# A change to a kernel

A Trainium2 kernel in Tile for eight cores. Each change is traced through the code before it is run; then its result is given, and at the end why.

## The inputs

From the reference program:

~~~python
kernel_name = 'mk_flamingo_gated_d1_seqx_r4_343800'
~~~

The reference program's inputs, by name, type and shape, before any split over the cores:

~~~text
x: bfloat16 [4, 1024, 256]
ctx_1024: bfloat16 [4, 77, 256]
g_xattn: bfloat16 [1]
g_ffn: bfloat16 [1]
L0_xattn_Wq: bfloat16 [256, 256]
L0_xattn_Wk: bfloat16 [256, 256]
L0_xattn_Wv: bfloat16 [256, 256]
L0_xattn_Wo: bfloat16 [256, 256]
L0_xattn_bq: bfloat16 [256]
L0_xattn_bk: bfloat16 [256]
L0_xattn_bv: bfloat16 [256]
L0_xattn_bo: bfloat16 [256]
L0_ffn_Wg: bfloat16 [256, 8]
L0_ffn_W1: bfloat16 [8, 256, 512]
L0_ffn_W2: bfloat16 [8, 512, 256]
~~~

## The kernel

This version passes the check below.

~~~python
from concourse import bass, mybir
import concourse.tile as tile
from concourse.libnrt import PhysicalAddress, get_dma_mask_from_physical, logical_to_physical_core_id
F32 = mybir.dt.float32
BF = mybir.dt.bfloat16
ACT = mybir.ActivationFunctionType
ALU = mybir.AluOpType
AX = mybir.AxisListType
D = 256
NH = 16
C = 77
E = 8
H = 512
NT = 4
TA = 116
def input_shard_spec():
    return {
        "x": (("core_a", "core_b"), "hbm", None),
        "ctx_1024": (("core_a", "core_b"), None, None),
    }
def kernel(tc, ins, outs):
    nc = tc.nc
    V, S, G, T, SP = nc.vector, nc.scalar, nc.gpsimd, nc.tensor, nc.sync
    out = outs[0]
    with (
        tc.sbuf_pool(name="const", bufs=1) as cp,
        tc.sbuf_pool(name="attn", bufs=NT) as ap,
        tc.sbuf_pool(name="moe", bufs=4) as mp_,
        tc.tile_pool(name="dram", bufs=NT, space=bass.MemoryType.DRAM) as dp,
        tc.psum_pool(name="psA", bufs=2) as psA,
        tc.psum_pool(name="psB", bufs=2) as psB,
        tc.psum_pool(name="psH", bufs=3) as psH,
        tc.psum_pool(name="psY", bufs=1) as psY,
    ):
        xv = ins["x"][0].rearrange("(p i) d -> p i d", i=NT)
        xin = cp.tile([128, NT, D], BF, name="xin")
        ctx = cp.tile([128, D], BF, name="ctx")
        wq = cp.tile([128, 2, 288], BF, name="wq")
        wk = cp.tile([128, 2, 288], BF, name="wk")
        wv = cp.tile([128, 2, D], BF, name="wv")
        wo = cp.tile([128, 2, D], BF, name="wo")
        wg = cp.tile([128, 2, E], BF, name="wg")
        rows = cp.tile([1, 3, 288], BF, name="rows")
        gin = cp.tile([128, 2], BF, name="gin")
        bob = cp.tile([128, D], BF, name="bob")
        def kpd(nm):
            return ins[nm].rearrange("(k p) d -> p k d", p=128)
        def row(nm):
            return ins[nm].rearrange("(o d) -> o d", o=1)
        SP.dma_start(out=xin[:, 0], in_=xv[:, 0])
        S.dma_start(out=ctx[:C, :], in_=ins["ctx_1024"][0])
        SP.dma_start(out=wk[:, :, 0:D], in_=kpd("L0_xattn_Wk"))
        S.dma_start(out=rows[:, 1, 0:D], in_=row("L0_xattn_bk"))
        SP.dma_start(out=wq[:, :, 0:D], in_=kpd("L0_xattn_Wq"))
        S.dma_start(out=rows[:, 0, 0:D], in_=row("L0_xattn_bq"))
        S.preload_act_table_set("natural_log_exp_and_others")
        SP.dma_start(out=xin[:, 1:NT], in_=xv[:, 1:NT])
        SP.dma_start(out=rows[:, 2, 0:D], in_=row("L0_xattn_bv"))
        SP.dma_start(out=wo[:], in_=kpd("L0_xattn_Wo"))
        SP.dma_start(out=wg[:], in_=kpd("L0_ffn_Wg"))
        w1 = []
        w2 = []
        for e in range(E):
            a = cp.tile([128, 2, H], BF, name=f"w1_{e}")
            SP.dma_start(out=a[:], in_=ins["L0_ffn_W1"][e].rearrange("(k p) h -> p k h", p=128))
            b = cp.tile([128, 4, D], BF, name=f"w2_{e}")
            SP.dma_start(out=b[:], in_=ins["L0_ffn_W2"][e].rearrange("(k p) d -> p k d", p=128))
            w1.append(a)
            w2.append(b)
        ident = cp.tile([128, 128], BF, name="ident")
        V.memset(ident[:], 1.0)
        G.affine_select(ident[:], ident[:], pattern=[[-1, 128]], compare_op=ALU.is_equal, fill=0.0, base=0, channel_multiplier=1)
        maskk = cp.tile([128, 6], F32, name="maskk")
        V.memset(maskk[:], 0.25)
        G.affine_select(maskk[:], maskk[:], pattern=[[-16, 6]], compare_op=ALU.is_ge, fill=0.0, base=0, channel_multiplier=1)
        G.affine_select(maskk[:], maskk[:], pattern=[[16, 6]], compare_op=ALU.is_ge, fill=0.0, base=15, channel_multiplier=-1)
        kbd = cp.tile([128, 3, 464], BF, name="kbd")
        V.memset(kbd[96:128], -1.0)
        V.memset(kbd[:, :, 462:464], 0.0)
        G.dma_start(out=wv[:], in_=kpd("L0_xattn_Wv"))
        for g in range(3):
            G.affine_select(
                kbd[96:102, g, 0:462].rearrange("p (h c) -> p h c", c=C), kbd[96:102, g, 0:462].rearrange("p (h c) -> p h c", c=C),
                pattern=[[-1, 6], [0, C]], compare_op=ALU.is_equal, fill=0.0, base=0, channel_multiplier=1,
            )
        ma = cp.tile([128, 2], F32, name="ma")
        mb = cp.tile([128, 2], F32, name="mb")
        for t, lo, hi in ((ma, C, TA), (mb, 2 * C - TA, 3 * C - TA)):
            V.memset(t[:], 1.0)
            G.affine_select(t[:, 0:1], t[:, 0:1], pattern=[[0, 1]], compare_op=ALU.is_ge, fill=0.0, base=lo - 1, channel_multiplier=-1)
            G.affine_select(t[:, 1:2], t[:, 1:2], pattern=[[0, 1]], compare_op=ALU.is_ge, fill=0.0, base=-lo, channel_multiplier=1)
            G.affine_select(t[:, 1:2], t[:, 1:2], pattern=[[0, 1]], compare_op=ALU.is_ge, fill=0.0, base=hi - 1, channel_multiplier=-1)
        G.dma_start(out=bob[:], in_=row("L0_xattn_bo").broadcast_to([128, D]))
        G.dma_start(out=gin[:, 0:1], in_=row("g_xattn").broadcast_to([128, 1]))
        G.dma_start(out=gin[:, 1:2], in_=row("g_ffn").broadcast_to([128, 1]))
        V.memset(wk[:, :, D:288], 0.0)
        V.memset(wq[:, :, D:288], 0.0)
        V.memset(rows[:, :, D:288], 0.0)
        ones1 = cp.tile([1, 128], BF, name="ones1")
        V.memset(ones1[:], 1.0)
        epst = cp.tile([128, 1], F32, name="epst")
        V.memset(epst[:], 1e-5)
        mpad = cp.tile([128, NT, 3, 102], BF, name="mpad")
        V.memset(mpad[:], 0.0)
        iot8 = cp.tile([128, E], F32, name="iot8")
        G.iota(iot8[:], pattern=[[1, E]], base=0, channel_multiplier=0, allow_small_or_imprecise_dtypes=True)
        qt = cp.tile([128, 3, 512], BF, name="qt")
        is0 = SP.partition_id() == 0
        cps = psB.tile([128, 2, 128], BF, name="cps", tag="b")
        for k in range(2):
            T.transpose(cps[:, k, 0:C], ctx[:C, k * 128:(k + 1) * 128], ident[:C, :C])
        ctxt = cp.tile([128, 2, 3, C], BF, name="ctxt")
        V.tensor_copy(ctxt[:, 0], cps[:, 0, 0:C].unsqueeze(1).broadcast_to([128, 3, C]))
        V.tensor_copy(ctxt[:, 1], cps[:, 1, 0:C].unsqueeze(1).broadcast_to([128, 3, C]))
        kps = psA.tile([128, 3, C], F32, name="kps", tag="a")
        bqc = psB.tile([128, 3], F32, name="bqc", tag="b")
        for g in range(3):
            for k in range(2):
                T.matmul(kps[0:96, g, :], lhsT=wk[:, k, 96 * g:96 * g + 96], rhs=ctxt[:, k, 0, :], start=k == 0, stop=False)
            T.matmul(kps[0:96, g, :], lhsT=rows[:, 1, 96 * g:96 * g + 96], rhs=ones1[:, 0:C], start=False, stop=True)
            T.matmul(bqc[0:96, g:g + 1], lhsT=rows[:, 0, 96 * g:96 * g + 96], rhs=ones1[:, 0:1], start=True, stop=True)
        bq = cp.tile([128, 3], F32, name="bq")
        S.copy(bq[0:96], bqc[0:96])
        for g in range(3):
            V.tensor_tensor(
                kbd[0:96, g, 0:462].rearrange("p (h c) -> p h c", c=C),
                kps[0:96, g].unsqueeze(1).broadcast_to([96, 6, C]),
                maskk[0:96].unsqueeze(2).broadcast_to([96, 6, C]),
                op=ALU.mult,
            )
        va = cp.tile([128, 5, 2, 17], BF, name="va")
        vbb = cp.tile([128, 5, 2, 17], BF, name="vbb")
        vc = cp.tile([128, 17], BF, name="vc")
        def values():
            for t, off, n, m, h0 in ((va, 0, TA, ma, 0), (vbb, TA, 3 * C - TA, mb, 1)):
                G.memset(t[:], 0.0)
                ps = psA.tile([128, D], F32, name="vps", tag="a")
                for k in range(2):
                    T.matmul(ps[0:n], lhsT=ctxt[:, k].rearrange("p r c -> p (r c)")[:, off:off + n], rhs=wv[:, k], start=k == 0, stop=False)
                T.matmul(ps[0:n], lhsT=ones1[:, 0:n], rhs=rows[:, 2, 0:D], start=False, stop=True)
                for hl in range(2):
                    src = ps[0:n, 0:240].rearrange("p (j h x) -> p j h x", h=3, x=16)[:, :, h0 + hl, :]
                    S.activation(t[0:n, :, hl, 0:16], src, ACT.Copy, scale=m[0:n, hl:hl + 1])
                G.tensor_copy(t[:, :, :, 16], m[:].unsqueeze(1).broadcast_to([128, 5, 2]))
                if h0 == 0:
                    G.memset(vc[:], 0.0)
                    S.activation(vc[0:n, 0:16], ps[0:n, 240:256], ACT.Copy, scale=m[0:n, 0:1])
                    G.tensor_copy(vc[:, 16:17], m[:, 0:1])
        tg = cp.tile([128, 2], F32, name="tg")
        tga, tgf = tg[:, 0:1], tg[:, 1:2]
        xb = cp.tile([128, NT, D], F32, name="xb")
        def gates():
            G.tensor_scalar(tg[:], gin[:], 2.0, 80.0, op0=ALU.mult, op1=ALU.min)
            S.activation(tg[:], tg[:], ACT.Exp)
            V.tensor_scalar(tg[:], tg[:], 1.0, None, op0=ALU.add)
            V.reciprocal(tg[:], tg[:])
            V.tensor_scalar(tg[:], tg[:], -2.0, 1.0, op0=ALU.mult, op1=ALU.add)
            bog = cp.tile([128, D], F32, name="bog")
            G.tensor_scalar(bog[:], bob[:], tga, 0.0, op0=ALU.mult, op1=ALU.add)
            for i in range(NT):
                G.tensor_tensor(xb[:, i], xin[:, i], bog[:], op=ALU.add)
        ob = cp.tile([128, NT, D], BF, name="ob")
        every = cp.tile([128, NT, 8, D], BF, name="every")
        outv = out[:, :, :].flatten().rearrange("(r p i d) -> p i r d", r=8, p=128, i=NT)
        def norm(dst, src, which):
            st = ap.tile([128, 6], F32, name="st" + which)
            V.bn_stats(st[:], src)
            mv = ap.tile([128, 2], F32, name="mv" + which)
            V.bn_aggr(mv[:], st[:])
            rs = ap.tile([128, 1], F32, name="rs" + which)
            S.activation(rs[:], mv[:, 1:2], ACT.Ln, bias=epst[:])
            S.activation(rs[:], rs[:], ACT.Exp, scale=-0.5)
            V.tensor_scalar(dst, src, mv[:, 0:1], rs[:], op0=ALU.subtract, op1=ALU.mult)
        x2s, xts, cws, bcs = {}, {}, {}, {}
        def attn(i):
            tsl = slice(i * 128, (i + 1) * 128)
            xn = ap.tile([128, D], BF, name="xn")
            norm(xn[:], xin[:, i], "a")
            yield
            tp = psB.tile([128, 2, 128], BF, name="tp", tag="b")
            for k in range(2):
                T.transpose(tp[:, k], xn[:, k * 128:(k + 1) * 128], ident[:])
            xt = ap.tile([128, 2, 128], BF, name="xt")
            S.copy(xt[:], tp[:])
            qp = psB.tile([128, 3, 128], F32, name="qp", tag="b")
            for g in range(3):
                for k in range(2):
                    T.matmul(qp[0:96, g], lhsT=wq[:, k, 96 * g:96 * g + 96], rhs=xt[:, k], start=k == 0, stop=k == 1)
            V.tensor_tensor(qt[0:96, :, tsl], qp[0:96], bq[0:96].unsqueeze(2).broadcast_to([96, 3, 128]), op=ALU.add)
            yield
            for g in range(3):
                sp = psA.tile([128, 512], F32, name="sp", tag="a")
                nh = 6 if g < 2 else 4
                T.matmul(sp[:, 0:nh * C], lhsT=qt[0:96, g, tsl], rhs=kbd[0:96, g, 0:nh * C], start=True, stop=True)
                V.tensor_reduce(mpad[:, i, g, 96:96 + nh], sp[:, 0:nh * C].rearrange("p (h c) -> p h c", c=C), axis=AX.X, op=ALU.max)
            yield
            mp = psB.tile([128, 3, 128], BF, name="mp", tag="b")
            for g in range(3):
                T.transpose(mp[0:102, g], mpad[:, i, g, :], ident[:])
            V.tensor_copy(qt[96:102, :, tsl], mp[96:102])
            ex = ap.tile([128, 11, 128], BF, name="ex")
            for b in range(3):
                n = 4 if b < 2 else 3
                sp = psA.tile([128, 4, 128], F32, name="spt", tag="a")
                for j in range(n):
                    t = 4 * b + j
                    g = t // 4
                    off = (t % 4 // 2) * 3 * C + (t % 2) * TA
                    T.matmul(sp[0:TA, j], lhsT=kbd[0:102, g, off:off + TA], rhs=qt[0:102, g, tsl], start=True, stop=True)
                S.activation(ex[0:TA, 4 * b:4 * b + n], sp[0:TA, 0:n], ACT.Exp)
            yield
            av = psB.tile([128, NH, 17], F32, name="av", tag="b")
            avf = av[:].rearrange("p h x -> p (h x)")
            for j in range(5):
                T.matmul(avf[:, 51 * j:51 * j + 34], lhsT=ex[0:TA, 2 * j], rhs=va[0:TA, j].rearrange("p h x -> p (h x)"), start=j == 0, stop=False, skip_group_check=True)
                T.matmul(avf[:, 51 * j + 17:51 * j + 51], lhsT=ex[0:TA, 2 * j + 1], rhs=vbb[0:TA, j].rearrange("p h x -> p (h x)"), start=False, stop=False, skip_group_check=True)
            T.matmul(avf[:, 255:272], lhsT=ex[0:TA, 10], rhs=vc[0:TA], start=False, stop=True, skip_group_check=True)
            rd = ap.tile([128, NH], F32, name="rd")
            V.reciprocal(rd[:], av[:, :, 16])
            o = ap.tile([128, NH, 16], BF, name="o")
            V.tensor_tensor(o[:], av[:, :, 0:16], rd[:].unsqueeze(2).broadcast_to([128, NH, 16]), op=ALU.mult)
            yield
            tp = psB.tile([128, 2, 128], BF, name="tp", tag="b")
            of = o[:].rearrange("p h x -> p (h x)")
            for k in range(2):
                T.transpose(tp[:, k], of[:, k * 128:(k + 1) * 128], ident[:])
            ot = ap.tile([128, 2, 128], BF, name="ot")
            S.copy(ot[:], tp[:])
            wps = psB.tile([128, D], F32, name="wps", tag="b")
            for k in range(2):
                T.matmul(wps[:], lhsT=ot[:, k], rhs=wo[:, k], start=k == 0, stop=k == 1)
            x2 = ap.tile([128, D], F32, name="x2")
            V.scalar_tensor_tensor(x2[:], wps[:], tga, xb[:, i], op0=ALU.mult, op1=ALU.add)
            yield
            xn2 = ap.tile([128, D], BF, name="xn2")
            norm(xn2[:], x2[:], "b")
            yield
            tp = psB.tile([128, 2, 128], BF, name="tp", tag="b")
            for k in range(2):
                T.transpose(tp[:, k], xn2[:, k * 128:(k + 1) * 128], ident[:])
            xt2 = ap.tile([128, 2, 128], BF, name="xt2")
            S.copy(xt2[:], tp[:])
            x2s[i], xts[i] = x2, xt2
            lp = psB.tile([128, E], F32, name="lp", tag="b")
            for k in range(2):
                T.matmul(lp[:], lhsT=xt2[:, k], rhs=wg[:, k], start=k == 0, stop=k == 1)
            lg = ap.tile([128, E], F32, name="lg")
            V.tensor_copy(lg[:], lp[:])
            yield
            m8 = ap.tile([128, 8], F32, name="m8")
            V.max(out=m8[:], in_=lg[:])
            ix = ap.tile([128, 8], mybir.dt.uint32, name="ix")
            V.max_index(out=ix[:], in_max=m8[:], in_values=lg[:])
            ixf = ap.tile([128, 2], F32, name="ixf")
            V.tensor_copy(ixf[:], ix[:, 0:2])
            nm = ap.tile([128, 1], F32, name="nm")
            V.tensor_scalar(nm[:], m8[:, 0:1], -1.0, None, op0=ALU.mult)
            ee = ap.tile([128, 8], F32, name="ee")
            ss = ap.tile([128, 1], F32, name="ss")
            S.activation(ee[:], m8[:], ACT.Exp, bias=nm[:], accum_out=ss[:])
            dn = ap.tile([128, 1], F32, name="dn")
            V.tensor_scalar(dn[:], ss[:], 1e-8, ee[:, 0:1], op0=ALU.mult, op1=ALU.add)
            V.tensor_tensor(dn[:], dn[:], ee[:, 1:2], op=ALU.add)
            w12 = ap.tile([128, 2], F32, name="w12")
            if i == 0:
                V.reciprocal(dn[:], dn[:])
                V.tensor_scalar(w12[:], ee[:, 0:2], dn[:], tgf, op0=ALU.mult, op1=ALU.mult)
            else:
                ld = ap.tile([128, 1], F32, name="ld")
                S.activation(ld[:], dn[:], ACT.Ln)
                V.tensor_scalar(ld[:], ld[:], m8[:, 0:1], -0.5, op0=ALU.add, op1=ALU.mult)
                S.activation(w12[:], m8[:, 0:2], ACT.Exp, bias=ld[:], scale=0.5)
            cw = ap.tile([128, E], F32 if i == 0 else BF, name="cw0" if i == 0 else "cw")
            c2 = ap.tile([128, E], F32, name="c2")
            c1 = ap.tile([128, E], F32, name="c1")
            V.tensor_scalar(c2[:], iot8[:], ixf[:, 1:2], w12[:, 1:2], op0=ALU.is_equal, op1=ALU.mult)
            V.tensor_scalar(c1[:], iot8[:], ixf[:, 0:1], w12[:, 0:1], op0=ALU.is_equal, op1=ALU.mult)
            V.tensor_tensor(cw[:], c1[:], c2[:], op=ALU.add)
            cws[i] = cw
            if i:
                ds = dp.tile([E, 128], BF, name="ds")
                SP.dma_start(out=ds[:].rearrange("e p -> p e"), in_=cw[:], allow_slow_non_contiguous=True)
                bc = ap.tile([128, E, 128], BF, name="bc")
                SP.dma_start(out=bc[:].rearrange("p e t -> p (e t)"), in_=ds[:].rearrange("e t -> (e t)").unsqueeze(0).broadcast_to([128, E * 128]))
                bcs[i] = bc
        units = {}
        def front(u):
            i, e = divmod(u, E)
            if i == 0:
                src = xts[i][:]
            else:
                if e % 2 == 0:
                    xs = mp_.tile([128, 2, 2, 128], BF, name="xs")
                    G.tensor_tensor(
                        xs[:], xts[i][:].unsqueeze(1).broadcast_to([128, 2, 2, 128]),
                        bcs[i][:, e:e + 2].unsqueeze(2).broadcast_to([128, 2, 2, 128]), op=ALU.mult,
                    )
                    units["xs"] = xs
                src = units["xs"][:, e % 2]
            hp = psH.tile([128, 4, 128], F32, name="hp")
            for h in range(4):
                for k in range(2):
                    T.matmul(hp[:, h], lhsT=w1[e][:, k, h * 128:(h + 1) * 128], rhs=src[:, k], start=k == 0, stop=k == 1)
            r = mp_.tile([128, 4, 128], BF, name="r")
            S.activation(r[:], hp[:], ACT.Relu)
            r2 = mp_.tile([128, 4, 128], BF, name="r2")
            V.tensor_tensor(r2[:], r[:], r[:], op=ALU.mult)
            units[u] = r2
        def back(u):
            i, e = divmod(u, E)
            r2 = units.pop(u)
            if i == 0 or e == 0:
                units["yp"] = psY.tile([128, D], F32, name="yp")
            yp = units["yp"]
            for h in range(4):
                T.matmul(yp[:], lhsT=r2[:, h], rhs=w2[e][:, h], start=h == 0 and (i == 0 or e == 0), stop=h == 3 and (i == 0 or e == E - 1))
            x2 = x2s[i]
            if i == 0:
                dst = ob[:, i] if e == E - 1 else x2[:]
                V.scalar_tensor_tensor(dst, yp[:], cws[i][:, e:e + 1], x2[:], op0=ALU.mult, op1=ALU.add)
            elif e == E - 1:
                V.scalar_tensor_tensor(ob[:, i], yp[:], tgf, x2[:], op0=ALU.mult, op1=ALU.add)
            if e == E - 1:
                send(i)
        with tc.collective(replica_groups=[list(range(8))], shared_outs=[every[:]], sems=NT) as cc:
            def send(i):
                for arm in tc.SwitchCoreId([mybir.EngineType.Pool], n=256):
                    me = int(arm) % 128
                    rank = arm.logical % 8
                    first = arm.logical - rank
                    def phys(r):
                        return logical_to_physical_core_id(first + r, arm.node_id_4, trn_type="TRN2")
                    if rank:
                        dst = PhysicalAddress.from_phys(phys(0), node_id=arm.node_id_4)
                        cc.remote_dma(
                            every[:, i, rank],
                            ob[:, i],
                            remote_sem=cc.sems[i],
                            pid=dst.pnc,
                            routing_id=dst.rid,
                            dma_engine_mask=get_dma_mask_from_physical(me, phys(0)),
                        )
                    else:
                        if i == 0:
                            cc.wait_entry_barrier(synchronizes=[every[:, i, 1:8]])
                        n = sum(get_dma_mask_from_physical(phys(r), me).bit_count() for r in range(1, 8))
                        cc.wait_inc(cc.sems[i], n, acquire=[every[:, i, 1:8]])
            def store(i):
                SP.dma_start(out=outv[:, i, 1:8], in_=every[:, i, 1:8], cond=is0, bounds_check="skip_entire_dma")
                S.dma_start(out=outv[:, i, 0], in_=ob[:, i])
            gens = [attn(i) for i in range(NT)]
            def step(i, n=1):
                for _ in range(n):
                    next(gens[i], None)
            step(0, 2)
            values()
            step(0, 1)
            gates()
            step(1, 2)
            step(0, 1)
            step(1, 1)
            step(0, 1)
            step(2, 1)
            step(0, 1)
            step(1, 1)
            step(0, 1)
            step(2, 1)
            step(0, 1)
            step(1, 1)
            LAG = 2
            sched = {0: [(0, 1), (2, 1)], 1: [(1, 1)], 2: [(3, 1), (1, 1)], 3: [(2, 1), (1, 1)], 4: [(1, 1), (3, 1)], 5: [(2, 1)], 6: [(2, 1)], 7: [(3, 1)],
                     8: [(2, 1)], 9: [(2, 1)], 10: [(2, 1), (3, 1)], 11: [(2, 1)], 12: [(3, 1)], 13: [(3, 1)], 14: [(3, 1)], 15: [(3, 1)], 16: [(3, 1)], 17: [(3, 1)], 18: [(3, 1)]}
            for u in range(NT * E + LAG):
                if u < NT * E:
                    if u % E == 0:
                        while u // E not in xts or (u and u // E not in bcs):
                            step(u // E)
                    front(u)
                if u >= LAG:
                    back(u - LAG)
                for i, n in sched.get(u, ()):
                    step(i, n)
            for i in range(NT):
                store(i)
~~~

## The check

Each version is built for the chip and then run in the instruction-level simulator with its race detector on. The run must end, and the outputs must be finite and agree with the reference within bounds. A version can fail by a data race, a semaphore race, a deadlock, NaN or inf, wrong values, a read of memory that it has not written, or a refusal by the build. The simulator fills memory that was never written with NaN and refuses most reads of bytes that still belong to an earlier tile. Tile gives a tile its slot at its first write; tiles of one tag take their slots in the order in which the code first writes them, while other ready work may be reordered; a deadlock over slots is found when the kernel is built.

## Change 1, to the kernel above

~~~diff
--- before.py
+++ after.py
@@ -26,6 +26,7 @@
         tc.sbuf_pool(name="const", bufs=1) as cp,
         tc.sbuf_pool(name="attn", bufs=NT) as ap,
         tc.sbuf_pool(name="moe", bufs=4) as mp_,
+        tc.sbuf_pool(name="scaled", bufs=8) as xp,
         tc.tile_pool(name="dram", bufs=NT, space=bass.MemoryType.DRAM) as dp,
         tc.psum_pool(name="psA", bufs=2) as psA,
         tc.psum_pool(name="psB", bufs=2) as psB,
@@ -40,22 +41,30 @@
         wv = cp.tile([128, 2, D], BF, name="wv")
         wo = cp.tile([128, 2, D], BF, name="wo")
         wg = cp.tile([128, 2, E], BF, name="wg")
-        rows = cp.tile([1, 3, 288], BF, name="rows")
+        rows = cp.tile([128, 4, 288], BF, name="rows")
+        ones = cp.tile([128, 128], BF, name="ones")
         gin = cp.tile([128, 2], BF, name="gin")
-        bob = cp.tile([128, D], BF, name="bob")
         def kpd(nm):
             return ins[nm].rearrange("(k p) d -> p k d", p=128)
         def row(nm):
             return ins[nm].rearrange("(o d) -> o d", o=1)
+        S.preload_act_table_set("natural_log_exp_and_others")
+        V.memset(ones[:], 1.0)
+        V.memset(rows[:], 0.0)
+        V.memset(wk[:, :, D:288], 0.0)
+        V.memset(wq[:, :, D:288], 0.0)
         SP.dma_start(out=xin[:, 0], in_=xv[:, 0])
         S.dma_start(out=ctx[:C, :], in_=ins["ctx_1024"][0])
         SP.dma_start(out=wk[:, :, 0:D], in_=kpd("L0_xattn_Wk"))
-        S.dma_start(out=rows[:, 1, 0:D], in_=row("L0_xattn_bk"))
+        S.dma_start(out=rows[0:1, 1, 0:D], in_=row("L0_xattn_bk"))
         SP.dma_start(out=wq[:, :, 0:D], in_=kpd("L0_xattn_Wq"))
-        S.dma_start(out=rows[:, 0, 0:D], in_=row("L0_xattn_bq"))
-        S.preload_act_table_set("natural_log_exp_and_others")
+        S.dma_start(out=rows[0:1, 0, 0:D], in_=row("L0_xattn_bq"))
         SP.dma_start(out=xin[:, 1:NT], in_=xv[:, 1:NT])
-        SP.dma_start(out=rows[:, 2, 0:D], in_=row("L0_xattn_bv"))
+        SP.dma_start(out=wv[:], in_=kpd("L0_xattn_Wv"))
+        SP.dma_start(out=rows[0:1, 2, 0:D], in_=row("L0_xattn_bv"))
+        SP.dma_start(out=rows[0:1, 3, 0:D], in_=row("L0_xattn_bo"))
+        SP.dma_start(out=gin[:, 0:1], in_=row("g_xattn").broadcast_to([128, 1]))
+        SP.dma_start(out=gin[:, 1:2], in_=row("g_ffn").broadcast_to([128, 1]))
         SP.dma_start(out=wo[:], in_=kpd("L0_xattn_Wo"))
         SP.dma_start(out=wg[:], in_=kpd("L0_ffn_Wg"))
         w1 = []
@@ -68,138 +77,154 @@
             w1.append(a)
             w2.append(b)
         ident = cp.tile([128, 128], BF, name="ident")
-        V.memset(ident[:], 1.0)
-        G.affine_select(ident[:], ident[:], pattern=[[-1, 128]], compare_op=ALU.is_equal, fill=0.0, base=0, channel_multiplier=1)
-        maskk = cp.tile([128, 6], F32, name="maskk")
-        V.memset(maskk[:], 0.25)
-        G.affine_select(maskk[:], maskk[:], pattern=[[-16, 6]], compare_op=ALU.is_ge, fill=0.0, base=0, channel_multiplier=1)
-        G.affine_select(maskk[:], maskk[:], pattern=[[16, 6]], compare_op=ALU.is_ge, fill=0.0, base=15, channel_multiplier=-1)
+        G.affine_select(ident[:], ones[:], pattern=[[-1, 128]], compare_op=ALU.is_equal, fill=0.0, base=0, channel_multiplier=1)
+        maskk = cp.tile([128, 6, C], BF, name="maskk")
+        quart = cp.tile([128, 1], BF, name="quart")
+        neg = cp.tile([128, 1], BF, name="neg")
+        V.memset(quart[:], 0.25)
+        V.memset(neg[:], -1.0)
+        G.affine_select(maskk[0:96], quart[0:96].unsqueeze(2).broadcast_to([96, 6, C]), pattern=[[-16, 6], [0, C]], compare_op=ALU.is_ge, fill=0.0, base=0, channel_multiplier=1)
+        G.affine_select(maskk[0:96], maskk[0:96], pattern=[[16, 6], [0, C]], compare_op=ALU.is_ge, fill=0.0, base=15, channel_multiplier=-1)
         kbd = cp.tile([128, 3, 464], BF, name="kbd")
-        V.memset(kbd[96:128], -1.0)
-        V.memset(kbd[:, :, 462:464], 0.0)
-        G.dma_start(out=wv[:], in_=kpd("L0_xattn_Wv"))
-        for g in range(3):
-            G.affine_select(
-                kbd[96:102, g, 0:462].rearrange("p (h c) -> p h c", c=C), kbd[96:102, g, 0:462].rearrange("p (h c) -> p h c", c=C),
-                pattern=[[-1, 6], [0, C]], compare_op=ALU.is_equal, fill=0.0, base=0, channel_multiplier=1,
-            )
+        V.memset(kbd[:, 2, 4 * C:464], 0.0)
+        V.memset(kbd[:, 0:2, 6 * C:464], 0.0)
+        mpad = cp.tile([128, NT, 3, 102], BF, name="mpad")
+        V.memset(mpad[:], 0.0)
+        epst = cp.tile([128, 1], F32, name="epst")
+        V.memset(epst[:], 1e-5)
+        iot8 = cp.tile([128, E], F32, name="iot8")
+        qt = cp.tile([128, 3, 512], BF, name="qt")
+        is0 = SP.partition_id() == 0
         ma = cp.tile([128, 2], F32, name="ma")
         mb = cp.tile([128, 2], F32, name="mb")
-        for t, lo, hi in ((ma, C, TA), (mb, 2 * C - TA, 3 * C - TA)):
-            V.memset(t[:], 1.0)
-            G.affine_select(t[:, 0:1], t[:, 0:1], pattern=[[0, 1]], compare_op=ALU.is_ge, fill=0.0, base=lo - 1, channel_multiplier=-1)
-            G.affine_select(t[:, 1:2], t[:, 1:2], pattern=[[0, 1]], compare_op=ALU.is_ge, fill=0.0, base=-lo, channel_multiplier=1)
-            G.affine_select(t[:, 1:2], t[:, 1:2], pattern=[[0, 1]], compare_op=ALU.is_ge, fill=0.0, base=hi - 1, channel_multiplier=-1)
-        G.dma_start(out=bob[:], in_=row("L0_xattn_bo").broadcast_to([128, D]))
-        G.dma_start(out=gin[:, 0:1], in_=row("g_xattn").broadcast_to([128, 1]))
-        G.dma_start(out=gin[:, 1:2], in_=row("g_ffn").broadcast_to([128, 1]))
-        V.memset(wk[:, :, D:288], 0.0)
-        V.memset(wq[:, :, D:288], 0.0)
-        V.memset(rows[:, :, D:288], 0.0)
-        ones1 = cp.tile([1, 128], BF, name="ones1")
-        V.memset(ones1[:], 1.0)
-        epst = cp.tile([128, 1], F32, name="epst")
-        V.memset(epst[:], 1e-5)
-        mpad = cp.tile([128, NT, 3, 102], BF, name="mpad")
-        V.memset(mpad[:], 0.0)
-        iot8 = cp.tile([128, E], F32, name="iot8")
-        G.iota(iot8[:], pattern=[[1, E]], base=0, channel_multiplier=0, allow_small_or_imprecise_dtypes=True)
-        qt = cp.tile([128, 3, 512], BF, name="qt")
-        is0 = SP.partition_id() == 0
-        cps = psB.tile([128, 2, 128], BF, name="cps", tag="b")
-        for k in range(2):
-            T.transpose(cps[:, k, 0:C], ctx[:C, k * 128:(k + 1) * 128], ident[:C, :C])
-        ctxt = cp.tile([128, 2, 3, C], BF, name="ctxt")
-        V.tensor_copy(ctxt[:, 0], cps[:, 0, 0:C].unsqueeze(1).broadcast_to([128, 3, C]))
-        V.tensor_copy(ctxt[:, 1], cps[:, 1, 0:C].unsqueeze(1).broadcast_to([128, 3, C]))
-        kps = psA.tile([128, 3, C], F32, name="kps", tag="a")
-        bqc = psB.tile([128, 3], F32, name="bqc", tag="b")
-        for g in range(3):
-            for k in range(2):
-                T.matmul(kps[0:96, g, :], lhsT=wk[:, k, 96 * g:96 * g + 96], rhs=ctxt[:, k, 0, :], start=k == 0, stop=False)
-            T.matmul(kps[0:96, g, :], lhsT=rows[:, 1, 96 * g:96 * g + 96], rhs=ones1[:, 0:C], start=False, stop=True)
-            T.matmul(bqc[0:96, g:g + 1], lhsT=rows[:, 0, 96 * g:96 * g + 96], rhs=ones1[:, 0:1], start=True, stop=True)
-        bq = cp.tile([128, 3], F32, name="bq")
-        S.copy(bq[0:96], bqc[0:96])
-        for g in range(3):
-            V.tensor_tensor(
-                kbd[0:96, g, 0:462].rearrange("p (h c) -> p h c", c=C),
-                kps[0:96, g].unsqueeze(1).broadcast_to([96, 6, C]),
-                maskk[0:96].unsqueeze(2).broadcast_to([96, 6, C]),
-                op=ALU.mult,
-            )
+        V.memset(ma[:], 1.0)
+        V.memset(mb[:], 1.0)
         va = cp.tile([128, 5, 2, 17], BF, name="va")
         vbb = cp.tile([128, 5, 2, 17], BF, name="vbb")
         vc = cp.tile([128, 17], BF, name="vc")
-        def values():
-            for t, off, n, m, h0 in ((va, 0, TA, ma, 0), (vbb, TA, 3 * C - TA, mb, 1)):
+        V.memset(vc[:], 0.0)
+        ctxt = cp.tile([128, 2, 3, C], BF, name="ctxt")
+        kb = cp.tile([128, 3, C], BF, name="kb")
+        def ctx_t():
+            cps = psB.tile([128, 2, 128], BF, name="cps", tag="b")
+            for k in range(2):
+                T.transpose(cps[:, k, 0:C], ctx[:C, k * 128:(k + 1) * 128], ident[:C, :C])
+            V.tensor_copy(ctxt[:, :, 0], cps[:, :, 0:C])
+            return cps
+        def ctx_rest():
+            S.copy(ctxt[:, :, 1:3], ctxt[:, :, 0:1].broadcast_to([128, 2, 2, C]))
+        def keys_mm():
+            kps = psH.tile([128, 3, C], F32, name="kps", tag="hp")
+            for g in range(3):
+                for k in range(2):
+                    T.matmul(kps[0:96, g, :], lhsT=wk[:, k, 96 * g:96 * g + 96], rhs=ctxt[:, k, 0, :], start=k == 0, stop=False)
+                T.matmul(kps[0:96, g, :], lhsT=rows[:, 1, 96 * g:96 * g + 96], rhs=ones[:, 0:C], start=False, stop=True)
+            S.copy(kb[0:96], kps[0:96])
+        def keys_bd(g, eng):
+            n = 6 if g < 2 else 4
+            eng.tensor_tensor(
+                kbd[0:96, g, 0:n * C].rearrange("p (h c) -> p h c", c=C),
+                kb[0:96, g].unsqueeze(1).broadcast_to([96, n, C]),
+                maskk[0:96, 0:n], op=ALU.mult,
+            )
+        def keys_ind(g):
+            n = 6 if g < 2 else 4
+            G.affine_select(
+                kbd[96:102, g, 0:n * C].rearrange("p (h c) -> p h c", c=C), neg[96:102].unsqueeze(2).broadcast_to([6, n, C]),
+                pattern=[[-1, n], [0, C]], compare_op=ALU.is_equal, fill=0.0, base=0, channel_multiplier=1,
+            )
+        def pool_consts():
+            for t, lo, hi in ((ma, C, TA), (mb, 2 * C - TA, 3 * C - TA)):
+                G.affine_select(t[:, 0:1], t[:, 0:1], pattern=[[0, 1]], compare_op=ALU.is_ge, fill=0.0, base=lo - 1, channel_multiplier=-1)
+                G.affine_select(t[:, 1:2], t[:, 1:2], pattern=[[0, 1]], compare_op=ALU.is_ge, fill=0.0, base=-lo, channel_multiplier=1)
+                G.affine_select(t[:, 1:2], t[:, 1:2], pattern=[[0, 1]], compare_op=ALU.is_ge, fill=0.0, base=hi - 1, channel_multiplier=-1)
+            for t, m in ((va, ma), (vbb, mb)):
                 G.memset(t[:], 0.0)
-                ps = psA.tile([128, D], F32, name="vps", tag="a")
-                for k in range(2):
-                    T.matmul(ps[0:n], lhsT=ctxt[:, k].rearrange("p r c -> p (r c)")[:, off:off + n], rhs=wv[:, k], start=k == 0, stop=False)
-                T.matmul(ps[0:n], lhsT=ones1[:, 0:n], rhs=rows[:, 2, 0:D], start=False, stop=True)
-                for hl in range(2):
-                    src = ps[0:n, 0:240].rearrange("p (j h x) -> p j h x", h=3, x=16)[:, :, h0 + hl, :]
-                    S.activation(t[0:n, :, hl, 0:16], src, ACT.Copy, scale=m[0:n, hl:hl + 1])
                 G.tensor_copy(t[:, :, :, 16], m[:].unsqueeze(1).broadcast_to([128, 5, 2]))
-                if h0 == 0:
-                    G.memset(vc[:], 0.0)
-                    S.activation(vc[0:n, 0:16], ps[0:n, 240:256], ACT.Copy, scale=m[0:n, 0:1])
-                    G.tensor_copy(vc[:, 16:17], m[:, 0:1])
+            G.tensor_copy(vc[:, 16:17], ma[:, 0:1])
+            G.iota(iot8[:], pattern=[[1, E]], base=0, channel_multiplier=0, allow_small_or_imprecise_dtypes=True)
+        def values(t, off, n, m, h0):
+            ps = psH.tile([128, D], F32, name="vps", tag="hp")
+            for k in range(2):
+                T.matmul(ps[0:n], lhsT=ctxt[:, k].rearrange("p r c -> p (r c)")[:, off:off + n], rhs=wv[:, k], start=k == 0, stop=False)
+            T.matmul(ps[0:n], lhsT=ones[:, 0:n], rhs=rows[:, 2, 0:D], start=False, stop=True)
+            for hl in range(2):
+                src = ps[0:n, 0:240].rearrange("p (j h x) -> p j h x", h=3, x=16)[:, :, h0 + hl, :]
+                S.activation(t[0:n, :, hl, 0:16], src, ACT.Copy, scale=m[0:n, hl:hl + 1])
+            if h0 == 0:
+                S.activation(vc[0:n, 0:16], ps[0:n, 240:256], ACT.Copy, scale=m[0:n, 0:1])
         tg = cp.tile([128, 2], F32, name="tg")
         tga, tgf = tg[:, 0:1], tg[:, 1:2]
-        xb = cp.tile([128, NT, D], F32, name="xb")
         def gates():
             G.tensor_scalar(tg[:], gin[:], 2.0, 80.0, op0=ALU.mult, op1=ALU.min)
             S.activation(tg[:], tg[:], ACT.Exp)
-            V.tensor_scalar(tg[:], tg[:], 1.0, None, op0=ALU.add)
+            G.tensor_scalar(tg[:], tg[:], 1.0, None, op0=ALU.add)
             V.reciprocal(tg[:], tg[:])
             V.tensor_scalar(tg[:], tg[:], -2.0, 1.0, op0=ALU.mult, op1=ALU.add)
-            bog = cp.tile([128, D], F32, name="bog")
-            G.tensor_scalar(bog[:], bob[:], tga, 0.0, op0=ALU.mult, op1=ALU.add)
-            for i in range(NT):
-                G.tensor_tensor(xb[:, i], xin[:, i], bog[:], op=ALU.add)
         ob = cp.tile([128, NT, D], BF, name="ob")
         every = cp.tile([128, NT, 8, D], BF, name="every")
         outv = out[:, :, :].flatten().rearrange("(r p i d) -> p i r d", r=8, p=128, i=NT)
-        def norm(dst, src, which):
+        x2s, xts, cws, bcs = {}, {}, {}, {}
+        def norm(dst, src, which, eng):
             st = ap.tile([128, 6], F32, name="st" + which)
             V.bn_stats(st[:], src)
             mv = ap.tile([128, 2], F32, name="mv" + which)
             V.bn_aggr(mv[:], st[:])
+            yield
             rs = ap.tile([128, 1], F32, name="rs" + which)
             S.activation(rs[:], mv[:, 1:2], ACT.Ln, bias=epst[:])
             S.activation(rs[:], rs[:], ACT.Exp, scale=-0.5)
-            V.tensor_scalar(dst, src, mv[:, 0:1], rs[:], op0=ALU.subtract, op1=ALU.mult)
-        x2s, xts, cws, bcs = {}, {}, {}, {}
+            yield
+            eng.tensor_scalar(dst, src, mv[:, 0:1], rs[:], op0=ALU.subtract, op1=ALU.mult)
+        def transposed(src, name):
+            tp = psB.tile([128, 2, 128], BF, name="tp", tag="b")
+            for k in range(2):
+                T.transpose(tp[:, k], src[:, k * 128:(k + 1) * 128], ident[:])
+            yield
+            t = ap.tile([128, 2, 128], BF, name=name)
+            S.copy(t[:], tp[:])
+            return t
         def attn(i):
             tsl = slice(i * 128, (i + 1) * 128)
             xn = ap.tile([128, D], BF, name="xn")
-            norm(xn[:], xin[:, i], "a")
-            yield
-            tp = psB.tile([128, 2, 128], BF, name="tp", tag="b")
-            for k in range(2):
-                T.transpose(tp[:, k], xn[:, k * 128:(k + 1) * 128], ident[:])
-            xt = ap.tile([128, 2, 128], BF, name="xt")
-            S.copy(xt[:], tp[:])
+            yield from norm(xn[:], xin[:, i], "a", V if i == 0 else G)
+            yield
+            xt = yield from transposed(xn, "xt")
+            yield
             qp = psB.tile([128, 3, 128], F32, name="qp", tag="b")
             for g in range(3):
                 for k in range(2):
-                    T.matmul(qp[0:96, g], lhsT=wq[:, k, 96 * g:96 * g + 96], rhs=xt[:, k], start=k == 0, stop=k == 1)
-            V.tensor_tensor(qt[0:96, :, tsl], qp[0:96], bq[0:96].unsqueeze(2).broadcast_to([96, 3, 128]), op=ALU.add)
-            yield
-            for g in range(3):
+                    T.matmul(qp[0:96, g], lhsT=wq[:, k, 96 * g:96 * g + 96], rhs=xt[:, k], start=k == 0, stop=False)
+                T.matmul(qp[0:96, g], lhsT=rows[:, 0, 96 * g:96 * g + 96], rhs=ones[:], start=False, stop=True)
+            yield
+            S.copy(qt[0:96, :, tsl], qp[0:96])
+            yield
+            def scores(g):
                 sp = psA.tile([128, 512], F32, name="sp", tag="a")
                 nh = 6 if g < 2 else 4
                 T.matmul(sp[:, 0:nh * C], lhsT=qt[0:96, g, tsl], rhs=kbd[0:96, g, 0:nh * C], start=True, stop=True)
+                return sp
+            def rowmax(g, sp):
+                nh = 6 if g < 2 else 4
                 V.tensor_reduce(mpad[:, i, g, 96:96 + nh], sp[:, 0:nh * C].rearrange("p (h c) -> p h c", c=C), axis=AX.X, op=ALU.max)
+            s0 = scores(0)
+            s1 = scores(1)
+            yield
+            rowmax(0, s0)
+            s2 = scores(2)
+            yield
+            rowmax(1, s1)
+            yield
+            rowmax(2, s2)
             yield
             mp = psB.tile([128, 3, 128], BF, name="mp", tag="b")
             for g in range(3):
                 T.transpose(mp[0:102, g], mpad[:, i, g, :], ident[:])
+            yield
             V.tensor_copy(qt[96:102, :, tsl], mp[96:102])
+            yield
             ex = ap.tile([128, 11, 128], BF, name="ex")
-            for b in range(3):
+            def shifted(b):
                 n = 4 if b < 2 else 3
                 sp = psA.tile([128, 4, 128], F32, name="spt", tag="a")
                 for j in range(n):
@@ -207,7 +232,19 @@
                     g = t // 4
                     off = (t % 4 // 2) * 3 * C + (t % 2) * TA
                     T.matmul(sp[0:TA, j], lhsT=kbd[0:102, g, off:off + TA], rhs=qt[0:102, g, tsl], start=True, stop=True)
+                return sp
+            def expo(b, sp):
+                n = 4 if b < 2 else 3
                 S.activation(ex[0:TA, 4 * b:4 * b + n], sp[0:TA, 0:n], ACT.Exp)
+            t0 = shifted(0)
+            yield
+            expo(0, t0)
+            t1 = shifted(1)
+            yield
+            expo(1, t1)
+            t2 = shifted(2)
+            yield
+            expo(2, t2)
             yield
             av = psB.tile([128, NH, 17], F32, name="av", tag="b")
             avf = av[:].rearrange("p h x -> p (h x)")
@@ -215,89 +252,94 @@
                 T.matmul(avf[:, 51 * j:51 * j + 34], lhsT=ex[0:TA, 2 * j], rhs=va[0:TA, j].rearrange("p h x -> p (h x)"), start=j == 0, stop=False, skip_group_check=True)
                 T.matmul(avf[:, 51 * j + 17:51 * j + 51], lhsT=ex[0:TA, 2 * j + 1], rhs=vbb[0:TA, j].rearrange("p h x -> p (h x)"), start=False, stop=False, skip_group_check=True)
             T.matmul(avf[:, 255:272], lhsT=ex[0:TA, 10], rhs=vc[0:TA], start=False, stop=True, skip_group_check=True)
+            yield
             rd = ap.tile([128, NH], F32, name="rd")
             V.reciprocal(rd[:], av[:, :, 16])
             o = ap.tile([128, NH, 16], BF, name="o")
             V.tensor_tensor(o[:], av[:, :, 0:16], rd[:].unsqueeze(2).broadcast_to([128, NH, 16]), op=ALU.mult)
             yield
-            tp = psB.tile([128, 2, 128], BF, name="tp", tag="b")
-            of = o[:].rearrange("p h x -> p (h x)")
-            for k in range(2):
-                T.transpose(tp[:, k], of[:, k * 128:(k + 1) * 128], ident[:])
-            ot = ap.tile([128, 2, 128], BF, name="ot")
-            S.copy(ot[:], tp[:])
+            ot = yield from transposed(o[:].rearrange("p h x -> p (h x)"), "ot")
+            yield
             wps = psB.tile([128, D], F32, name="wps", tag="b")
             for k in range(2):
-                T.matmul(wps[:], lhsT=ot[:, k], rhs=wo[:, k], start=k == 0, stop=k == 1)
+                T.matmul(wps[:], lhsT=ot[:, k], rhs=wo[:, k], start=k == 0, stop=False)
+            T.matmul(wps[:], lhsT=ones[:], rhs=rows[:, 3, 0:D], start=False, stop=True)
+            yield
             x2 = ap.tile([128, D], F32, name="x2")
-            V.scalar_tensor_tensor(x2[:], wps[:], tga, xb[:, i], op0=ALU.mult, op1=ALU.add)
-            yield
+            V.scalar_tensor_tensor(x2[:], wps[:], tga, xin[:, i], op0=ALU.mult, op1=ALU.add)
             xn2 = ap.tile([128, D], BF, name="xn2")
-            norm(xn2[:], x2[:], "b")
-            yield
-            tp = psB.tile([128, 2, 128], BF, name="tp", tag="b")
-            for k in range(2):
-                T.transpose(tp[:, k], xn2[:, k * 128:(k + 1) * 128], ident[:])
-            xt2 = ap.tile([128, 2, 128], BF, name="xt2")
-            S.copy(xt2[:], tp[:])
+            yield from norm(xn2[:], x2[:], "b", V)
+            yield
+            xt2 = yield from transposed(xn2, "xt2")
             x2s[i], xts[i] = x2, xt2
+            yield
             lp = psB.tile([128, E], F32, name="lp", tag="b")
             for k in range(2):
                 T.matmul(lp[:], lhsT=xt2[:, k], rhs=wg[:, k], start=k == 0, stop=k == 1)
+            yield
             lg = ap.tile([128, E], F32, name="lg")
             V.tensor_copy(lg[:], lp[:])
-            yield
             m8 = ap.tile([128, 8], F32, name="m8")
             V.max(out=m8[:], in_=lg[:])
+            nm = ap.tile([128, 1], F32, name="nm")
+            V.tensor_scalar(nm[:], m8[:, 0:1], -1.0, None, op0=ALU.mult)
             ix = ap.tile([128, 8], mybir.dt.uint32, name="ix")
             V.max_index(out=ix[:], in_max=m8[:], in_values=lg[:])
             ixf = ap.tile([128, 2], F32, name="ixf")
             V.tensor_copy(ixf[:], ix[:, 0:2])
-            nm = ap.tile([128, 1], F32, name="nm")
-            V.tensor_scalar(nm[:], m8[:, 0:1], -1.0, None, op0=ALU.mult)
+            yield
             ee = ap.tile([128, 8], F32, name="ee")
             ss = ap.tile([128, 1], F32, name="ss")
             S.activation(ee[:], m8[:], ACT.Exp, bias=nm[:], accum_out=ss[:])
+            yield
             dn = ap.tile([128, 1], F32, name="dn")
             V.tensor_scalar(dn[:], ss[:], 1e-8, ee[:, 0:1], op0=ALU.mult, op1=ALU.add)
             V.tensor_tensor(dn[:], dn[:], ee[:, 1:2], op=ALU.add)
-            w12 = ap.tile([128, 2], F32, name="w12")
-            if i == 0:
-                V.reciprocal(dn[:], dn[:])
-                V.tensor_scalar(w12[:], ee[:, 0:2], dn[:], tgf, op0=ALU.mult, op1=ALU.mult)
-            else:
+            def spread(w12, name, dt):
+                c2 = ap.tile([128, E], F32, name="c2")
+                c1 = ap.tile([128, E], F32, name="c1")
+                cw = ap.tile([128, E], dt, name=name)
+                V.tensor_scalar(c2[:], iot8[:], ixf[:, 1:2], w12[:, 1:2], op0=ALU.is_equal, op1=ALU.mult)
+                V.tensor_scalar(c1[:], iot8[:], ixf[:, 0:1], w12[:, 0:1], op0=ALU.is_equal, op1=ALU.mult)
+                V.tensor_tensor(cw[:], c1[:], c2[:], op=ALU.add)
+                return cw
+            if NY[i]:
+                rn = ap.tile([128, 1], F32, name="rn")
+                V.reciprocal(rn[:], dn[:])
+                w12 = ap.tile([128, 2], F32, name="w12")
+                V.tensor_scalar(w12[:], ee[:, 0:2], rn[:], tgf, op0=ALU.mult, op1=ALU.mult)
+                cws[i] = spread(w12, "cw", F32)
+            if NY[i] < E:
                 ld = ap.tile([128, 1], F32, name="ld")
                 S.activation(ld[:], dn[:], ACT.Ln)
+                yield
                 V.tensor_scalar(ld[:], ld[:], m8[:, 0:1], -0.5, op0=ALU.add, op1=ALU.mult)
-                S.activation(w12[:], m8[:, 0:2], ACT.Exp, bias=ld[:], scale=0.5)
-            cw = ap.tile([128, E], F32 if i == 0 else BF, name="cw0" if i == 0 else "cw")
-            c2 = ap.tile([128, E], F32, name="c2")
-            c1 = ap.tile([128, E], F32, name="c1")
-            V.tensor_scalar(c2[:], iot8[:], ixf[:, 1:2], w12[:, 1:2], op0=ALU.is_equal, op1=ALU.mult)
-            V.tensor_scalar(c1[:], iot8[:], ixf[:, 0:1], w12[:, 0:1], op0=ALU.is_equal, op1=ALU.mult)
-            V.tensor_tensor(cw[:], c1[:], c2[:], op=ALU.add)
-            cws[i] = cw
-            if i:
+                yield
+                s12 = ap.tile([128, 2], F32, name="s12")
+                S.activation(s12[:], m8[:, 0:2], ACT.Exp, bias=ld[:], scale=0.5)
+                yield
+                sw = spread(s12, "sw", BF)
                 ds = dp.tile([E, 128], BF, name="ds")
-                SP.dma_start(out=ds[:].rearrange("e p -> p e"), in_=cw[:], allow_slow_non_contiguous=True)
+                SP.dma_start(out=ds[:].rearrange("e p -> p e"), in_=sw[:], allow_slow_non_contiguous=True)
                 bc = ap.tile([128, E, 128], BF, name="bc")
-                SP.dma_start(out=bc[:].rearrange("p e t -> p (e t)"), in_=ds[:].rearrange("e t -> (e t)").unsqueeze(0).broadcast_to([128, E * 128]))
+                n = E - NY[i]
+                SP.dma_start(out=bc[:, NY[i]:].rearrange("p e t -> p (e t)"), in_=ds[NY[i]:].rearrange("e t -> (e t)").unsqueeze(0).broadcast_to([128, n * 128]))
                 bcs[i] = bc
+        NY = [8, 4, 0, 0]
+        xss = {}
         units = {}
+        def scale(i, e, eng):
+            xs = xp.tile([128, 2, 2, 128], BF, name="xs")
+            eng.tensor_tensor(
+                xs[:], xts[i][:].unsqueeze(1).broadcast_to([128, 2, 2, 128]),
+                bcs[i][:, e:e + 2].unsqueeze(2).broadcast_to([128, 2, 2, 128]), op=ALU.mult,
+            )
+            xss[i, e] = xs[:, 0]
+            xss[i, e + 1] = xs[:, 1]
         def front(u):
             i, e = divmod(u, E)
-            if i == 0:
-                src = xts[i][:]
-            else:
-                if e % 2 == 0:
-                    xs = mp_.tile([128, 2, 2, 128], BF, name="xs")
-                    G.tensor_tensor(
-                        xs[:], xts[i][:].unsqueeze(1).broadcast_to([128, 2, 2, 128]),
-                        bcs[i][:, e:e + 2].unsqueeze(2).broadcast_to([128, 2, 2, 128]), op=ALU.mult,
-                    )
-                    units["xs"] = xs
-                src = units["xs"][:, e % 2]
-            hp = psH.tile([128, 4, 128], F32, name="hp")
+            src = xts[i][:] if e < NY[i] else xss[i, e]
+            hp = psH.tile([128, 4, 128], F32, name="hp", tag="hp")
             for h in range(4):
                 for k in range(2):
                     T.matmul(hp[:, h], lhsT=w1[e][:, k, h * 128:(h + 1) * 128], rhs=src[:, k], start=k == 0, stop=k == 1)
@@ -309,19 +351,18 @@
         def back(u):
             i, e = divmod(u, E)
             r2 = units.pop(u)
-            if i == 0 or e == 0:
+            first = e <= NY[i]
+            last = e < NY[i] or e == E - 1
+            if first:
                 units["yp"] = psY.tile([128, D], F32, name="yp")
             yp = units["yp"]
             for h in range(4):
-                T.matmul(yp[:], lhsT=r2[:, h], rhs=w2[e][:, h], start=h == 0 and (i == 0 or e == 0), stop=h == 3 and (i == 0 or e == E - 1))
-            x2 = x2s[i]
-            if i == 0:
+                T.matmul(yp[:], lhsT=r2[:, h], rhs=w2[e][:, h], start=h == 0 and first, stop=h == 3 and last)
+            if last:
+                x2 = x2s[i]
                 dst = ob[:, i] if e == E - 1 else x2[:]
-                V.scalar_tensor_tensor(dst, yp[:], cws[i][:, e:e + 1], x2[:], op0=ALU.mult, op1=ALU.add)
-            elif e == E - 1:
-                V.scalar_tensor_tensor(ob[:, i], yp[:], tgf, x2[:], op0=ALU.mult, op1=ALU.add)
-            if e == E - 1:
-                send(i)
+                w = cws[i][:, e:e + 1] if e < NY[i] else tgf
+                V.scalar_tensor_tensor(dst, yp[:], w, x2[:], op0=ALU.mult, op1=ALU.add)
         with tc.collective(replica_groups=[list(range(8))], shared_outs=[every[:]], sems=NT) as cc:
             def send(i):
                 for arm in tc.SwitchCoreId([mybir.EngineType.Pool], n=256):
@@ -346,39 +387,63 @@
                         n = sum(get_dma_mask_from_physical(phys(r), me).bit_count() for r in range(1, 8))
                         cc.wait_inc(cc.sems[i], n, acquire=[every[:, i, 1:8]])
             def store(i):
+                SP.dma_start(out=outv[:, i, 0], in_=ob[:, i])
                 SP.dma_start(out=outv[:, i, 1:8], in_=every[:, i, 1:8], cond=is0, bounds_check="skip_entire_dma")
-                S.dma_start(out=outv[:, i, 0], in_=ob[:, i])
             gens = [attn(i) for i in range(NT)]
-            def step(i, n=1):
-                for _ in range(n):
+            def step(*tiles):
+                for i in tiles:
                     next(gens[i], None)
-            step(0, 2)
-            values()
-            step(0, 1)
-            gates()
-            step(1, 2)
-            step(0, 1)
-            step(1, 1)
-            step(0, 1)
-            step(2, 1)
-            step(0, 1)
-            step(1, 1)
-            step(0, 1)
-            step(2, 1)
-            step(0, 1)
-            step(1, 1)
-            LAG = 2
-            sched = {0: [(0, 1), (2, 1)], 1: [(1, 1)], 2: [(3, 1), (1, 1)], 3: [(2, 1), (1, 1)], 4: [(1, 1), (3, 1)], 5: [(2, 1)], 6: [(2, 1)], 7: [(3, 1)],
-                     8: [(2, 1)], 9: [(2, 1)], 10: [(2, 1), (3, 1)], 11: [(2, 1)], 12: [(3, 1)], 13: [(3, 1)], 14: [(3, 1)], 15: [(3, 1)], 16: [(3, 1)], 17: [(3, 1)], 18: [(3, 1)]}
-            for u in range(NT * E + LAG):
-                if u < NT * E:
-                    if u % E == 0:
-                        while u // E not in xts or (u and u // E not in bcs):
-                            step(u // E)
-                    front(u)
-                if u >= LAG:
-                    back(u - LAG)
-                for i, n in sched.get(u, ()):
-                    step(i, n)
+            def until(d, i):
+                while i not in d:
+                    step(i)
+            def scales(i):
+                until(bcs, i)
+                for e in range(NY[i], E, 2):
+                    scale(i, e, V if e == NY[i] else G)
+            with tc.manual_schedule(engines={getattr(mybir.EngineType, n) for n in ("PE", "DVE", "Activation", "Pool")}):
+                ctx_t()
+                step(0)
+                keys_mm()
+                step(0, 0)
+                keys_bd(0, V)
+                keys_ind(0)
+                keys_bd(1, V)
+                step(0, 0)
+                ctx_rest()
+                keys_bd(2, G)
+                keys_ind(1)
+                keys_ind(2)
+                step(0, 0, 1)
+                pool_consts()
+                step(0, 1, 0, 1, 0, 1)
+                values(va, 0, TA, ma, 0)
+                step(0, 1, 0, 1)
+                gates()
+                values(vbb, TA, 3 * C - TA, mb, 1)
+                step(0, 0, 1, 0, 1, 0, 1, 0, 1, 2)
+                n = 0
+                while 0 not in xts:
+                    step(0, 1)
+                    n += 1
+                    if n % 2:
+                        step(2)
+                plan = [(0, 1)] * 6 + [(1, 2)] * 4 + [(2, 1)] * 4 + [(2,), (2, 3)] * 8 + [(3,)] * 30
+                acts = {4: [("scale", 1)], 10: [("send", 0)], 13: [("scale", 2)], 18: [("send", 1)], 21: [("scale", 3)], 26: [("send", 2)], 33: [("send", 3)]}
+                LAG = 2
+                N = NT * E
+                for u in range(N + LAG):
+                    if u < N:
+                        until(xts, u // E)
+                        if (u // E, u % E) not in xss and u % E >= NY[u // E]:
+                            scales(u // E)
+                        front(u)
+                    step(*(plan.pop(0) if plan else ()))
+                    if u >= LAG:
+                        if NY[(u - LAG) // E]:
+                            until(cws, (u - LAG) // E)
+                        back(u - LAG)
+                    for what, *a in acts.get(u, ()):
+                        {"scale": scales, "send": send}[what](*a)
+                    step(*(plan.pop(0) if plan else ()))
             for i in range(NT):
                 store(i)
~~~

### Trace

1. The diff, in order.
- Pool `xp` has 8 slots of 1024 bytes.
- `rows` becomes [128, 4, 288], `ones` [128, 128] replaces `ones1`, and `bob`, `bog`, `xb` and `bq` go.
- Memsets move ahead of the loads. `wv`, `gin` and the bias rows of `L0_xattn_bv` and `L0_xattn_bo` load on SP.
- `maskk` becomes bf16 [128, 6, C]. `kbd` is built from `kb`, `quart` and `neg`.
- `kps` and `vps` move to PSUM tag `hp`.
- `attn` gets many more yields, and the last `tensor_scalar` of its first norm runs on Pool for tiles 1 to 3.
- `NY = [8, 4, 0, 0]` mixes output weighting and input scaling.
- Everything up to the last `send` runs in `tc.manual_schedule` for PE, DVE, Activation and Pool.
- The local store moves to SP.

2. Bias rows. Does a K=128 matmul read unwritten rows? `V.memset(rows[:], 0.0)` covers all 128 partitions, and the DMAs then fill only `rows[0:1, j, 0:D]`. With `ones` all 1.0 the product is row 0 plus 127 zeros. For g=2, columns 192:288 use the zeroed tail of `wk`, `wq` and `rows`. The query bias now enters `qp` and the output bias enters `wps`, so `wps*tga + xin` equals the old `wps*tga + xin + bo*tga`. Closed.

3. `kbd` coverage. Rows 0:96 come from `keys_bd` over n*C columns: 462, 462, 308. Rows 96:102 come from `keys_ind` over the same columns. The rest is zero from `kbd[:, 2, 4 * C:464]` and `kbd[:, 0:2, 6 * C:464]`. The largest read is off 231+116=347 to 463, below 464. For t=10, columns 231:347 hold head 3 and then zeros. Those zeros give exp 1, which meets zero rows of `vc`. `neg` and `quart` are memset on all partitions before the selects. Rounding of `kb` to bf16 followed by an exact 0.25 leaves the value unchanged. No gap.

4. Values. `va` and `vbb` are zeroed and column 16 is filled in `pool_consts`, ahead of the Activation writes to columns 0:16. `vc` is zeroed by DVE. `ctxt[:, :, 1:3]` is filled by `ctx_rest` before `values` reads it. Pool operands (`kb`, `maskk`, `xin`, `mv`, `rs`, `tg`) are all in SBUF, so the Trainium skill's PSUM page, which bars GpSimd from PSUM, is respected. Each DVE operation takes at most one PSUM tensor. Both halves of each DVE input pair start at partition 0.

5. Fixed queue order: can a slot wait form a cycle? The segments of `attn` are numbered 1 to 34: s0,s1 in 8; s2 in 9; t0 in 14; t1 in 15; t2 in 16; av 18; tp 20; wps 22; tp 26; xt2 27; lp 28.
The long step line runs 0:13, 0:14, 1:7, 0:15, 1:8, 0:16, 1:9, 0:17, 1:10, 2:1.
Tag `a` (2 slots): tile 1's s0 takes t0's slot, freed by `expo(0)` already issued. Tile 1's s1 waits for `expo(1)`, issued later in 0:16, but that instruction needs only t1, already ahead on PE. Tile 0's t2 waits for tile 1's `rowmax(0)` in 1:9, which needs only s0. Tile 1's s2 waits for `rowmax(1)`, which needs only s1. No cycle.

6. Tag `b` (2 slots). Before the loop: cps, tp0, qp0, tp1, mp0, qp1. Each finds a reader already issued. The `while` loop takes ten trips: av0, mp1, tp0, wps0, tp2, av1, tp0, qp2, tp1. For av1 at trip 8, wps0 was read in 0:23 at trip 6.
At u=0, lp0 (0:28) meets qp2 and tp1 both unread. qp2's copy 2:7 comes only at u=3, behind Activation's relu of u=1, whose matmuls follow lp0 on PE. That would close a cycle if lp0 had to take qp2's slot. Slots come from a free pool, though. tp1's copy 1:21 is issued just after lp0, behind only relu u=0, whose matmuls precede lp0. The slot of tp1 frees and lp0 proceeds. wps1, tp1 and lp1 then reuse it after 0:29, 1:23 and 1:27. At u=13, lp2 finds qp3 held but tp2 freed by 2:27. Closed, given the free pool.

7. Loop bookkeeping. Tile 0 reaches 0:31, which sets `cws[0]`, at u=1, before `back(0)` at u=2. `xts[1]` is set at u=3. `scale` 1 at u=4 runs 1:30 to 1:34 and fills `xss[1, 4..7]`. `scale` 2 at u=13 and 3 at u=21 come before u=16 and u=24. `xp` serves 10 tiles in 8 slots. The ninth and tenth come at u=21, after tile 1's readers at u=12 to 15. `c1` and `c2` serve 5 tiles in 4 slots, and the first one's reader is long issued. `hp` has 3 slots with the relu issued beside each matmul. Each `yp` is read before the next `first`.

8. Mixed weighting. For tile 1, e=0..3 each start and stop and use `cws`. e=4 starts, e=7 stops, and `tgf` scales the sum. The scaled input carries exp(0.5*m - 0.5*(m1 + ln dn)), the square root of the weight. relu then square restores it. Only `bc[:, 4:]` is loaded and only e=4..7 are read. Tiles 2 and 3 take `first` at e=0 and `last` at e=7.

9. Sends. `send(0)` at u=10 follows `back(7)` at u=9. `send(1)` at 18 follows `back(15)` at 17, `send(2)` at 26 follows `back(23)` at 25, and `send(3)` follows `back(31)` in the same trip. Rank 0's Pool waits on peers that do not wait on it past entry, so later Pool work is delayed but not cyclic. The stores read `ob` and `every` through tracked tiles after the acquire. How `manual_schedule` treats the switch arms is not in the printed lines.

10. Space. PSUM uses 2+2+3+1 = 8 banks, as before. SBUF grows by about 8 KiB for `xs` plus small tiles, far below the limit.

11. Weighing. No unwritten read, lost addend or unordered access was found. The riskiest new access is lp0's slot at u=0, closed by `S.copy(t[:], tp[:])` of tile 1, which frees a slot without needing later PE work. A slot deadlock at build is the remaining possibility. The forecast is a pass.

Verdict before the run: it passes the check (chance of passing: 73 in 100).

### Result

The version passed the check.

## Why change 1 passed

A near version read memory that it had not written, or went out of bounds:

~~~text
concourse.bass_interp.WorkerFailure: Worker process crashed during simulation: 1 (exit code 1), 2 (exit code 1), 3 (exit code 1), 4 (exit code 1), 5 (exit code 1), 6 (exit code 1), 7 (exit code 1), 8 (exit code 1)
Worker 1 raised RuntimeError: Attempt to read data for sbuf tensor kbd_190 (id: 36) accessed memory that's partially uninitialized
(The other workers' errors are in this exception's `raised`, and on stderr.)
~~~

From that version to this one:

~~~diff
--- before.py
+++ after.py
@@ -87,4 +87,6 @@
         G.affine_select(maskk[0:96], maskk[0:96], pattern=[[16, 6], [0, C]], compare_op=ALU.is_ge, fill=0.0, base=15, channel_multiplier=-1)
         kbd = cp.tile([128, 3, 464], BF, name="kbd")
+        V.memset(kbd[:, 2, 4 * C:464], 0.0)
+        V.memset(kbd[:, 0:2, 6 * C:464], 0.0)
         mpad = cp.tile([128, NT, 3, 102], BF, name="mpad")
         V.memset(mpad[:], 0.0)
~~~

The weakest place is the edge of `kbd`. `keys_bd` and `keys_ind` write only `n*C` columns: 0:462 for g=0 and 1, 0:308 for g=2. `shifted` reads `kbd[0:102, g, off:off + TA]` with TA=116. At t=3 and t=7, off is 231+116=347, so the read is 347:463 and takes column 462. At t=10, off is 231, so 231:347 takes columns 308:347. `V.memset(kbd[:, 0:2, 6 * C:464], 0.0)` and `V.memset(kbd[:, 2, 4 * C:464], 0.0)` write those columns on all partitions. The zeros give scores of 0 and exp 1, which meet zero rows: row 115 of `vbb` and rows 77:116 of `vc`.

The near version differs only by these two memsets, and its message calls `kbd_190` "partially uninitialized". The message names no read; likely it was t=3 at g=0, the first to pass 462. The deciding rule is the simulator's refusal of unwritten bytes, from the message and the check.

In the kernel before the change, the block multiply filled 0:462 for all three g, `V.memset(kbd[96:128], -1.0)` covered the indicator rows, and `V.memset(kbd[:, :, 462:464], 0.0)` covered the edge.

The trace in hindsight. Step 3 decided it: it set written columns against the largest reads and named both memsets. Its "The rest is zero" is too wide: rows 102:128 below column `n*C` are never written, but every read of `kbd` stops at row 102 or before. Step 1 is false in "Everything up to the last `send`": the loads, the memsets and the selects of `ident` and `maskk` stand before `with tc.manual_schedule`. Step 9 is too wide in "Rank 0's Pool waits on peers": past `cc.wait_entry_barrier`, `cc.wait_inc` executes nothing by default and itself holds no engine; later accesses to `every[:, i, 1:8]` wait for the count. Step 10 is false in "grows by about 8 KiB for `xs`": its slots go from 4 to 8 at 1024 bytes, a growth of 4096 bytes, and the removed `xb` gave back 4096. Step 6 rested on a free slot pool, and step 9 left the switch arms under `manual_schedule` open; the pass settles both for this build and simulator. A chip run was not run.

To carry over. When a change narrows the writes to a padded tile, compute the last column of every later read window for each group, and find the line that writes the columns between the new edge and that end.
